# A change to a kernel

A Trainium2 kernel in raw Bass. Each change is traced through the code before it is run; then its result is given, and at the end why.

## The inputs

The reference program's inputs, by name, type and shape:

~~~text
L0_attn_hidden_states: float32 [4, 512, 256]
L0_attn_norm1_w: float32 [256]
L0_attn_in_proj_w: float32 [256, 1288]
L0_attn_conv_w: float32 [768, 4]
L0_attn_conv_b: float32 [768]
L0_attn_dt_bias: float32 [8]
L0_attn_A_log: float32 [8]
L0_attn_D_param: float32 [8]
L0_attn_mixer_norm_w: float32 [512]
L0_attn_out_proj_w: float32 [512, 256]
L0_attn_norm2_w: float32 [256]
L0_attn_gate_w: float32 [256, 704]
L0_attn_up_w: float32 [256, 704]
L0_attn_down_w: float32 [704, 256]
L0_ffn_gate_w: float32 [256, 8]
L0_ffn_w1: float32 [8, 256, 896]
L0_ffn_w2: float32 [8, 896, 256]
L0_ffn_w3: float32 [8, 256, 896]
~~~

## The kernel

This version passes the check below. Parts that the changes do not touch are left out, as marked.

~~~python
from contextlib import ExitStack
import numpy as np
import concourse.bass as bass
from concourse import mybir
P = 128
SEQS, SEQ = 4, 512
TOKENS = SEQS * SEQ
CH = SEQ // P
D = 256
KD = D // P
INNER = 512
HEADS, HD = 8, 64
STATE = 128
CONV = INNER + 2 * STATE
CB = CONV // P
TAPS = 4
PROJ = 2 * INNER + 2 * STATE + HEADS
INTER = 704
JB = -(-INTER // P)
REST = INTER - (JB - 1) * P
assert 2 * REST == P
E, TOP = 8, 2
M = 896
MB = M // P
SQ = 32
HALF = M // 2
TILES = TOKENS * TOP // P + E - 1
LIST = TOKENS // P
SLOT_TILES = E * LIST + TILES - E - LIST + 1
EXPERT = 2 * KD * M + MB * D
EARLY = 2
assert EARLY % 2 == 0 and E % 2 == 0 and TILES % 2 == 1
LN_EPS, RMS_EPS = 1e-5, 1e-6
SERIES = 8
F32 = mybir.dt.float32
I32 = mybir.dt.int32
ALU = mybir.AluOpType
ACT = mybir.ActivationFunctionType
AX = mybir.AxisListType.X
C_ID, C_UPTO, C_AFTER, C_BEFORE, C_ONES = 0, P, 2 * P, 3 * P, 4 * P
C_RANK = 5 * P
C_LISTS = C_RANK + E
C_FULL = C_LISTS + E
C_TILE = C_FULL + LIST
C_ROW = C_TILE + TILES
C_TOKEN = C_ROW + 1
C_POW = C_TOKEN + SEQS * CH
N_CONST = C_POW + 4
V_N1, V_MN, V_N2 = 0, KD, KD + 4
V_CW = V_N2 + KD
V_CB = V_CW + CB * TAPS
V_DTB = V_CB + CB
V_ALOG = V_DTB + HEADS
V_D = V_ALOG + HEADS
N_VEC = V_D + HEADS
# ... lines 56 to 74 left out
    def __init__(self, eng, sem, length):
        self.eng, self.sem, self.length = eng, sem, length
    def start(self, n):
        self.n, self.k = n, 0
    def then(self, ins):
        self.k += 1
        assert self.k <= self.length
        ins.then_inc(self.sem, 1)
        self.eng.wait_ge(self.sem, self.n * self.length + self.k)
    def end(self):
        assert self.k == self.length, (self.k, self.length)
def nth(n, per, k):
    return n * per + (k + 1)
def build(nc, hidden, vecs, consts, empty, in_proj, out_proj, gate_w, up_w, down_w,
          router_w, w1, w2, w3, out):
    xn_rows = nc.dram_tensor("xn_rows", [TOKENS + P, D], F32).ap()
    lists = nc.dram_tensor("lists", [SLOT_TILES * P, 2], F32).ap()
    ctx = ExitStack()
    with ctx:
        def sem(name):
            return ctx.enter_context(nc.semaphore(name))
        COLS = 53200
        big = ctx.enter_context(nc.sbuf_tensor("big", [P, COLS], F32))
        at = [EARLY * EXPERT]
        def cols(*shape):
            n = int(np.prod(shape))
            a = at[0]
            at[0] += n
            assert at[0] <= COLS, at[0]
            v = big[:, a:a + n]
            if len(shape) == 2:
                v = v.rearrange("p (a b) -> p a b", b=shape[1])
            if len(shape) == 3:
                v = v.rearrange("p (a b c) -> p a b c", b=shape[1], c=shape[2])
            return v
# ... lines 110 to 116 left out
        xdt = cols(2, INNER)
        xdtd = cols(2, INNER)
        xsd = cols(2, INNER)
        bg = cols(2, 2 * P)
        gm = cols(2, P)
        mda = cols(2, HEADS * P)
        em = cols(2, HEADS * P)
        yb = cols(2, INNER)
        yTs = cols(4, P)
        st = cols(INNER)
        ab = cols(D)
        junk_y = cols(INNER)
        SOON = at[0] // EXPERT
# ... lines 130 to 141 left out
        dec = cols(3, CH, HEADS)
        dtx, dta, dtu, dtd, dtr, dts, dts2, dtq, dtp, dtl, dtv, dA = (cols(CH, HEADS) for _ in range(12))
# ... lines 144 to 146 left out
        cur_mv = cols(CH, 2)
        st6b = cols(CH, 6)
        mv2 = cols(CH, 2)
        late_end = at[0]
        at[0] = E * EXPERT
        moe_small = at[0]
        xg = cols(2, KD * P)
# ... lines 154 to 191 left out
        tri_upto = cst[:, C_UPTO:C_UPTO + P]
        tri_after = cst[:, C_AFTER:C_AFTER + P]
# ... lines 194 to 197 left out
        ps = ctx.enter_context(nc.psum_tensor("ps", [P, 8 * 512], F32))
        def bank(k, n=1):
            return ps[:, k * 512:(k + n) * 512]
# ... lines 201 to 205 left out
        dt_ps, dt_taken, dt_abs, dt_exp, dA_ready, dec_ps, dec_taken = map(sem, ("dt_ps", "dt_taken", "dt_abs", "dt_exp", "dA_ready", "dec_ps", "dec_taken"))
        xbc_ps, tap_done, conv_taken, xc_ready = map(sem, ("xbc_ps", "tap_done", "conv_taken", "xc_ready"))
        z_ps, z_taken = map(sem, ("z_ps", "z_taken"))
        xs_ps, xs_taken, bg_ps, bg_taken, seg_ps, seg_taken = map(sem, ("xs_ps", "xs_taken", "bg_ps", "bg_taken", "seg_ps", "seg_taken"))
        mda_ready, xdt_ready, xdtd_ready, xsd_ready, em_ready = map(sem, ("mda_ready", "xdt_ready", "xdtd_ready", "xsd_ready", "em_ready"))
        off_ps, off_scaled, y_ps, y_taken, s_ps, s_taken, y3_ready, y4_ready, ssy_ready, ry_ready = map(sem, ("off_ps", "off_scaled", "y_ps", "y_taken", "s_ps", "s_taken", "y3_ready", "y4_ready", "ssy_ready", "ry_ready"))
        yT_ps, yT_taken, o_ps, o_taken, xh_ready, ssh_ready, rh_ready = map(sem, ("yT_ps", "yT_taken", "o_ps", "o_taken", "xh_ready", "ssh_ready", "rh_ready"))
        h2_ready, h2T_ps, h2T0_taken, h2T1_taken = map(sem, ("h2_ready", "h2T_ps", "h2T0_taken", "h2T1_taken"))
# ... lines 214 to 223 left out
        ALL = slice(0, CH)
        HALVES = ((SEQS - 1, slice(0, CH // 2)), (SEQS, slice(CH // 2, CH)))
        def over_seqs(eng, body):
            body(0, False, True)
            with eng.Fori(1, SEQS - 1) as b:
                body(b, True, True)
            body(SEQS - 1, True, False)
        block = ctx.enter_context(nc.Block())
        @block.sync
        def _(sp):
            xv = hidden.rearrange("(t p) d -> p t d", p=P)
            sp.dma_start(x[:, 0:CH, :], xv[:, 0:CH, :]).then_inc(x_first, 16)
            sp.dma_start(cst, consts).then_inc(small_in, 16)
            sp.dma_start(vec, vecs).then_inc(small_in, 16)
            sp.dma_start(win, in_proj.rearrange("(k p) n -> p k n", p=P)).then_inc(win_in, 16)
            sp.dma_start(wout, out_proj.rearrange("(k p) n -> p k n", p=P)).then_inc(wout_in, 16)
            sp.dma_start(x[:, CH:, :], xv[:, CH:, :]).then_inc(x_rest, 16)
            for w, full_part, half_part in ((gate_w, wgate, 0), (up_w, wup, REST)):
                w = w.rearrange("(k p) n -> p k n", p=P)
                sp.dma_start(full_part, w[:, :, 0:INTER - REST]).then_inc(rest_in, 16)
                sp.dma_start(wlast[:, :, half_part:half_part + REST], w[:, :, INTER - REST:INTER]).then_inc(rest_in, 16)
            sp.dma_start(wdown[:, 0:JB - 1, :], down_w[0:(JB - 1) * P, :].rearrange("(k p) n -> p k n", p=P)).then_inc(rest_in, 16)
            sp.dma_start(wdown[P - REST:P, JB - 1, :], down_w[(JB - 1) * P:INTER, :]).then_inc(rest_in, 16)
            sp.dma_start(wr, router_w.rearrange("(k p) n -> p k n", p=P)).then_inc(rest_in, 16)
            sp.dma_start(lists, empty).then_inc(lists_in, 16)
            sp.wait_ge(zeroed, 1)
            sp.dma_start(xn_rows[TOKENS:, :], zero).then_inc(pads_out, 16)
            sp.dma_start(out[TOKENS:, :], zero).then_inc(pads_out, 16)
            def load_expert(e, done):
                a = e * EXPERT
                for w, off in ((w1, 0), (w3, KD * M)):
                    sp.dma_start(big[:, a + off:a + off + KD * M].rearrange("p (k n) -> p k n", k=KD),
                                 w[e].rearrange("(k p) n -> p k n", p=P)).then_inc(done, 16)
                sp.dma_start(big[:, a + 2 * KD * M:a + EXPERT].rearrange("p (k n) -> p k n", k=MB),
                             w2[e].rearrange("(k p) n -> p k n", p=P)).then_inc(done, 16)
            def load_next(e):
                if e > EARLY:
                    sp.wait_ge(expert_in, 48 * (e - EARLY))
                load_expert(e, expert_in)
            for e in range(EARLY):
                load_expert(e, early_in)
            x1_rows = out[0:TOKENS, :].rearrange("(t p) d -> p t d", p=P)
            xn_tiles = xn_rows[0:TOKENS, :].rearrange("(t p) d -> p t d", p=P)
            def body(b, prev, nxt):
                sp.wait_ge(down_taken, nth(b, CH, CH - 1))
                sp.dma_start(x1_rows[:, bass.ds(b * CH, CH), :], x[:, bass.ds(b * CH, CH), :]).then_inc(x1_out, 16)
                sp.wait_ge(xn_ready, nth(b, 1, 0) if nxt else SEQS + 1)
                sp.dma_start(xn_tiles[:, bass.ds(b * CH, CH), :], xn).then_inc(xn_out, 16)
            body(0, False, True)
            with sp.Fori(1, SEQS - 1) as b:
                body(b, True, True)
            sp.wait_ge(o_taken, SEQS * CH)
            sp.wait_ge(ssy_ready, SEQS * CH)
            for e in range(EARLY, SOON):
                load_next(e)
            body(SEQS - 1, True, False)
            sp.wait_ge(x1_out, 16 * SEQS)
            sp.wait_ge(xn_out, 16 * SEQS)
            sp.wait_ge(lg_ps, SEQS + 1)
            sp.wait_ge(rec_out, 16 * CH * TOP * SEQS)
            sp.dma_start(rec0, lists[0:P, :]).then_inc(rec0_in, 16)
            for half in range(2):
                sp.wait_ge(xg_in[half], 16)
            for e in range(SOON, E):
                load_next(e)
            sp.wait_ge(pads_out, 32)
            sp.wait_ge(lists_in, 16)
        @block.tensor
        def _(pe):
            mm = nc.tensor.matmul
            def transposed(out_ap, in_ap, n=P):
                return nc.tensor.transpose(out_ap, in_ap, ident[0:n, 0:n])
# ... lines 296 to 301 left out
            def dt_(n):
                pe.wait_ge(hT0_taken, nth(n, 1, 0))
                pe.wait_ge(hT1_taken, nth(n, 1, 0))
                for t in range(CH):
                    for k in range(KD):
                        last = mm(bank(1)[:, t * HEADS:(t + 1) * HEADS], hT[:, k, t * P:(t + 1) * P],
                                  win[:, k, PROJ - HEADS:PROJ], start=(k == 0), stop=(k == KD - 1))
                last.then_inc(dt_ps, 1)
            def dec_(n):
                pe.wait_ge(dA_ready, nth(n, 1, 0))
                for i, tri in enumerate((tri_after, tri_upto, ones)):
                    last = mm(bank(1)[:, i * CH * HEADS:(i + 1) * CH * HEADS], tri,
                              dA.rearrange("p a b -> p (a b)"), start=True, stop=True)
                last.then_inc(dec_ps, 1)
            def xbc_(n, j):
                if j >= 2:
                    pe.wait_ge(conv_taken, nth(n, CB, j - 2))
                for k in range(KD):
                    last = mm(bank(4 + j % 2), win[:, k, INNER + j * P:INNER + (j + 1) * P], hT[:, k, :],
                              start=(k == 0), stop=(k == KD - 1))
                last.then_inc(xbc_ps, 1)
            def z_(b, t):
                if t >= 2:
                    pe.wait_ge(z_taken, nth(b, CH, t - 2))
                elif t == 1:
                    pe.wait_ge(dec_taken, nth(b, 1, 0))
                for k in range(KD):
                    last = mm(bank(t % 2), hT[:, k, t * P:(t + 1) * P], win[:, k, 0:INNER],
                              start=(k == 0), stop=(k == KD - 1))
                last.then_inc(z_ps, 1)
            def front(b, c, prev):
                l = slice(c * P, (c + 1) * P)
                if c == 0:
                    pe.wait_ge(xc_ready, nth(b, CB, CB - 1))
                    if prev:
                        pe.wait_ge(gate_taken, nth(b - 1, JB, JB - 3))
                        pe.wait_ge(up_taken, nth(b - 1, JB, JB - 3))
                else:
                    pe.wait_ge(xs_taken, nth(b, CH, c - 1))
                for j in range(4):
                    last = transposed(bank(2)[:, j * P:(j + 1) * P], xc[:, j, l])
                last.then_inc(xs_ps, 1)
                if c > 0:
                    pe.wait_ge(bg_taken, nth(b, CH, c - 1))
                transposed(bank(3)[:, 0:P], xc[:, 4, l])
                mm(bank(3)[:, P:2 * P], xc[:, 4, l], xc[:, 5, l], start=True, stop=True).then_inc(bg_ps, 1)
            def seg_(b, c, prev):
                pe.wait_ge(mda_ready, nth(b, CH, c))
                if c > 0:
                    pe.wait_ge(seg_taken, nth(b, CH, c - 1))
                else:
                    pe.wait_ge(conv_taken, nth(b, CB, CB - 1))
                for i in range(2):
                    last = mm(bank(4 + i), tri_after, mda[:, c % 2, i * 512:(i + 1) * 512], start=True, stop=True)
                last.then_inc(seg_ps, 1)
            def back(b, c, prev):
                l = slice(c * P, (c + 1) * P)
                if c == 0:
                    if prev:
                        pe.wait_ge(down_taken, b * CH)
                else:
                    pe.wait_ge(y_taken, nth(b, CH, c - 1))
                    pe.wait_ge(s_taken, nth(b, CH - 1, c - 1))
                    mm(bank(7), xc[:, 5, l], st, start=True, stop=True).then_inc(off_ps, 1)
                pe.wait_ge(em_ready, nth(b, CH, c))
                pe.wait_ge(xdt_ready, nth(b, CH, c))
                for hh in range(HEADS):
                    last = mm(bank(6)[:, hh * HD:(hh + 1) * HD], em[:, c % 2, hh * P:(hh + 1) * P],
                              xdt[:, c % 2, hh * HD:(hh + 1) * HD], start=True, stop=True)
                last.then_inc(y_ps, 1)
                if c < CH - 1:
                    pe.wait_ge(xdtd_ready, nth(b, CH - 1, c))
                    if c == 0 and not prev:
                        pe.wait_ge(z_taken, CH)
                    mm(bank(1), bg[:, c % 2, 0:P], xdtd[:, c % 2, :], start=True, stop=True).then_inc(s_ps, 1)
            def yT_(b, c):
                pe.wait_ge(y4_ready, nth(b, CH, c))
                if c > 0:
                    pe.wait_ge(o_taken, nth(b, CH, c - 1))
                for j in range(4):
                    last = transposed(bank(0)[:, j * P:(j + 1) * P], yb[:, c % 2, j * P:(j + 1) * P])
                last.then_inc(yT_ps, 1)
            def out_(b, c):
                pe.wait_ge(yT_taken, nth(b, CH, c))
                if isinstance(b, int) and b == 0 and c == 0:
                    pe.wait_ge(wout_scaled, 1)
                for k in range(4):
                    last = mm(bank(0)[:, 0:D], yTs[:, k, :], wout[:, k, :], start=(k == 0), stop=(k == 3))
                last.then_inc(o_ps, 1)
# ... lines 391 to 398 left out
            def logits(n, t, b):
                pe.wait_ge(xnT_taken, nth(n, CH, t))
                pe.wait_ge(bg_taken, nth(b, CH, min(t + 1, CH - 1)))
                for k in range(KD):
                    last = mm(bank(3)[:, D + t * E:D + (t + 1) * E], xnT[:, k, :], wr[:, k, :], start=(k == 0), stop=(k == KD - 1))
                if t == CH - 1:
                    last.then_inc(lg_ps, 1)
            def positions(n, ts=ALL):
                pe.wait_ge(sel_ready, nth(n, 1, 0))
                s = sel[:, ts, :].rearrange("p a b -> p (a b)")
                to = slice(ts.start * E, ts.stop * E)
                mm(bank(6)[:, to], tri_before, s, start=True, stop=True)
                mm(bank(6)[:, CH * E:][:, to], ones, s, start=True, stop=True).then_inc(pos_ps, 1)
# ... lines 412 to 428 left out
            def mlp_up(b, j, nxt):
                if isinstance(b, int) and b == 0 and j == 0:
                    pe.wait_ge(rest_in, 16 * 7)
                bk = 2 * (j % 2) if j < JB - 1 else 7
                if j == 0:
                    pe.wait_ge(h2T0_taken, nth(b, 1, 0))
                    pe.wait_ge(h2T1_taken, nth(b, 1, 0))
                    pe.wait_ge(o_taken, nth(b, CH, CH - 1))
                    if nxt:
                        pe.wait_ge(z_taken, nth(b + 1, CH, CH - 1))
                elif 2 <= j < JB - 1:
                    pe.wait_ge(gate_taken, nth(b, JB, j - 2))
                if j == JB - 1:
                    for k in range(KD):
                        last = mm(bank(bk), wlast[:, k, :], h2T[:, k, :], start=(k == 0), stop=(k == KD - 1))
                    last.then_inc(gate_ps, 1)
                    return
                for k in range(KD):
                    last = mm(bank(bk), wgate[:, k, j * P:(j + 1) * P], h2T[:, k, :], start=(k == 0), stop=(k == KD - 1))
                last.then_inc(gate_ps, 1)
                if j >= 2:
                    pe.wait_ge(up_taken, nth(b, JB, j - 2))
                for k in range(KD):
                    last = mm(bank(bk + 1), wup[:, k, j * P:(j + 1) * P], h2T[:, k, :], start=(k == 0), stop=(k == KD - 1))
                last.then_inc(up_ps, 1)
# ... lines 454 to 474 left out
            for t in range(CH):
                xbc_(0, t + 2)
                z_(0, t)
            seg_(0, 0, False)
            front(0, 0, False)
            def body(b, prev, nxt):
                for c in range(CH):
                    if c + 1 < CH:
                        seg_(b, c + 1, prev)
                    if prev and c > 0:
                        logits(b - 1, c - 1, b)
                    if c + 1 < CH:
# ... lines 487 to 500 left out
                if nxt:
                    pe.wait_ge(bg_taken, nth(b, CH, CH - 1))
                    hT_(b + 1)
                yT_(b, CH - 1)
                if nxt:
                    pe.wait_ge(s_taken, nth(b, CH - 1, CH - 2))
                    dt_(b + 1)
                    pe.wait_ge(seg_taken, nth(b, CH, CH - 1))
                    xbc_(b + 1, 0)
                out_(b, CH - 1)
                if nxt:
# ... lines 512 to 530 left out
                else:
                    pe.wait_ge(s_taken, nth(b, CH - 1, CH - 2))
                    pe.wait_ge(bg_taken, nth(b, CH, CH - 1))
                    pe.wait_ge(seg_taken, nth(b, CH, CH - 1))
                for j in range(JB):
                    mlp_up(b, j, nxt)
                    if prev and j == 1:
                        positions(b - 1)
                    if nxt and j == JB - 2:
                        seg_(b + 1, 0, True)
                if nxt:
                    front(b + 1, 0, True)
                for t in range(CH):
# ... lines 544 to 613 left out
        def _(act):
            A = nc.scalar.activation
            act.wait_ge(small_in, 32)
            A(aneg, vec[:, V_ALOG:V_ALOG + HEADS], ACT.Exp).then_inc(aneg_exp, 1)
            def hT0(n):
                act.wait_ge(hT_ps, nth(n, 2, 0))
                A(hT[:, 0, :], bank(2), ACT.Copy, scale=vec[:, V_N1:V_N1 + 1]).then_inc(hT0_taken, 1)
            def dt_e(n):
                act.wait_ge(dt_abs, nth(n, 1, 0))
                A(dtu, dta, ACT.Exp, scale=-1.0).then_inc(dt_exp, 1)
            def dec_e(n):
                act.wait_ge(dec_ps, nth(n, 1, 0))
                A(dec.rearrange("p a b c -> p (a b c)"), bank(1)[:, 0:3 * CH * HEADS], ACT.Exp).then_inc(dec_taken, 1)
            def tap(n, j):
                act.wait_ge(xbc_ps, nth(n, CB, j))
                w = V_CW + j * TAPS + TAPS - 1
                A(xc[:, j, :], bank(4 + j % 2), ACT.Identity, scale=vec[:, w:w + 1],
                  bias=vec[:, V_CB + j:V_CB + j + 1]).then_inc(tap_done, 1)
            def conv_silu(n, j):
                act.wait_ge(conv_taken, nth(n, CB, j))
                A(xc[:, j, :], xc[:, j, :], ACT.Silu).then_inc(xc_ready, 1)
            def decay(b, c):
                act.wait_ge(seg_ps, nth(b, CH, c))
                A(em[:, c % 2, :], bank(4, 2), ACT.Exp).then_inc(seg_taken, 1)
            def front(b, c):
                act.wait_ge(xs_ps, nth(b, CH, c))
                if not (isinstance(b, int) and b == 0 and c == 0):
                    act.wait_ge(xdt_ready, b * CH + c)
                    act.wait_ge(xsd_ready, b * CH + c)
                A(xs, bank(2), ACT.Copy).then_inc(xs_taken, 1)
                act.wait_ge(bg_ps, nth(b, CH, c))
                A(bg[:, c % 2, :], bank(3)[:, 0:2 * P], ACT.Copy).then_inc(bg_taken, 1)
            def x_D(b, c):
                act.wait_ge(xs_taken, nth(b, CH, c))
                if not (isinstance(b, int) and b == 0 and c < 2):
                    act.wait_ge(y_taken, b * CH + c - 1)
                for hh in range(HEADS):
                    q = slice(hh * HD, (hh + 1) * HD)
                    last = A(xsd[:, c % 2, q], xs[:, q], ACT.Copy, scale=vec[:, V_D + hh:V_D + hh + 1])
                last.then_inc(xsd_ready, 1)
            def z_silu(b, t):
                act.wait_ge(z_ps, nth(b, CH, t))
                A(sz[:, t, :], bank(t % 2), ACT.Silu).then_inc(z_taken, 1)
            def yT_copy(b, c):
                act.wait_ge(yT_ps, nth(b, CH, c))
                A(yTs.rearrange("p a b -> p (a b)"), bank(0), ACT.Copy).then_inc(yT_taken, 1)
            def xnT_copy(n, t):
                act.wait_ge(xnT_ps, nth(n, CH, t))
                A(xnT.rearrange("p k n -> p (k n)"), bank(2)[:, 0:D], ACT.Copy).then_inc(xnT_taken, 1)
            def logits_copy(n):
                act.wait_ge(lg_ps, nth(n, 1, 0))
                A(lg.rearrange("p a b -> p (a b)"), bank(3)[:, D:D + CH * E], ACT.Copy).then_inc(lg_taken, 1)
            def square_y(b, c):
                act.wait_ge(y4_ready, nth(b, CH, c))
# ... lines 668 to 686 left out
            conv_silu(0, CB - 1)
            decay(0, 0)
            front(0, 0)
            def body(b, prev, nxt):
                x_D(b, 0)
                for c in range(CH):
                    if c + 1 < CH:
                        decay(b, c + 1)
                        front(b, c + 1)
                    if c >= 1:
                        yT_copy(b, c - 1)
                    if prev:
                        xnT_copy(b - 1, c)
                    if c >= 1:
                        square_y(b, c - 1)
                    if c + 1 < CH:
                        x_D(b, c + 1)
                    if c >= 2:
                        square_h(b, c - 2)
                if prev:
                    logits_copy(b - 1)
                square_h(b, CH - 2)
                if nxt:
                    hT0(b + 1)
                yT_copy(b, CH - 1)
                if nxt:
                    dt_e(b + 1)
                if prev:
                    route_exp(b - 1)
                square_y(b, CH - 1)
                if nxt:
                    tap(b + 1, 0)
                    tap(b + 1, 1)
                square_h(b, CH - 1)
                if nxt:
                    dec_e(b + 1)
                    conv_silu(b + 1, 0)
                    z_silu(b + 1, 0)
                    z_silu(b + 1, 1)
                    tap(b + 1, 2)
                    conv_silu(b + 1, 1)
                    tap(b + 1, 3)
                    z_silu(b + 1, 2)
                    z_silu(b + 1, 3)
                act.wait_ge(h2T_ps, nth(b, 2, 0))
                A(h2T[:, 0, :], bank(6), ACT.Copy, scale=vec[:, V_N2:V_N2 + 1]).then_inc(h2T0_taken, 1)
                if nxt:
                    conv_silu(b + 1, 2)
                    tap(b + 1, 4)
                    conv_silu(b + 1, 3)
                    tap(b + 1, 5)
                for j in range(JB):
                    if nxt and j < 2:
                        conv_silu(b + 1, 4 + j)
                    act.wait_ge(gate_ps, nth(b, JB, j))
                    if j >= 2:
                        act.wait_ge(up_taken, nth(b, JB, j - 2))
                    src, dst = (slice(0, P), slice(0, P)) if j < JB - 1 else (slice(0, REST), slice(P - REST, P))
                    A(sg[dst, j % 2, :], bank(2 * (j % 2) if j < JB - 1 else 7)[src, :], ACT.Silu).then_inc(gate_taken, 1)
                    if nxt and j == JB - 2:
                        decay(b + 1, 0)
                if nxt:
                    front(b + 1, 0)
            over_seqs(act, body)
            for part, (n, ts) in enumerate(HALVES):
                q = slice(ts.start * P, ts.stop * P)
                act.wait_ge(xnT_ps, (SEQS - 1) * CH + 1 + part)
                A(h2T[:, :, q], bank(2, 2).rearrange("p (k n) -> p k n", k=KD)[:, :, q], ACT.Copy).then_inc(xnT_taken, 1)
                act.wait_ge(lg_ps, n + 1)
                A(lg[:, ts, :].rearrange("p a b -> p (a b)"), bank(4 + part)[:, ts.start * E:ts.stop * E], ACT.Copy).then_inc(lg_taken, 1)
                act.wait_ge(route_d, n + 1)
                A(re_[:, ts, :], rd[:, ts, :], ACT.Exp).then_inc(route_e, 1)
# ... lines 759 to 774 left out
        def _(v):
            V = nc.vector
            idle = cols(8)
            def pass_wait(k):
                V.memset(idle[:, k:k + 1], 0.0)
# ... lines 780 to 785 left out
            def ln1_stats(n):
                if isinstance(n, int) and n == 0:
                    v.wait_ge(x_first, 16)
                ln1.start(n)
                for t in range(CH):
                    last = V.bn_stats(st6[:, t, :], x[:, bass.ds(n * CH + t, 1), :].rearrange("p a d -> p (a d)"))
                ln1.then(last)
                pass_wait(0)
                for t in range(CH):
                    last = V.bn_aggr(mv[:, t, :], st6[:, t, :])
                ln1.then(last)
                ln1.end()
                V.tensor_scalar_add(ve, mv[:, :, 1], LN_EPS).then_inc(ln1_var, 1)
# ... lines 799 to 830 left out
            def conv_taps(n, j):
                conv.start(n * CB + j)
                v.wait_ge(tap_done, nth(n, CB, j))
                for s in range(1, TAPS):
                    w = V_CW + j * TAPS + TAPS - 1 - s
                    last = V.scalar_tensor_tensor(xc[:, j, s:SEQ], bank(4 + j % 2)[:, 0:SEQ - s], vec[:, w:w + 1],
                                                  xc[:, j, s:SEQ], ALU.mult, ALU.add)
                    if s < TAPS - 1:
                        conv.then(last)
                conv.end()
                last.then_inc(conv_taken, 1)
            def heads(a):
                return a.rearrange("p (h q) -> p h q", h=HEADS)
            def over_head(a, n=HD):
                return a.unsqueeze(2).to_broadcast([P, HEADS, n])
            def front(b, c):
                v.wait_ge(bg_taken, nth(b, CH, c))
                V.tensor_tensor(gm[:, c % 2, :], bg[:, c % 2, P:2 * P], tri_upto, ALU.mult).then_inc(gm_step, 1)
                v.wait_ge(gm_step, nth(b, CH, c))
                v.wait_ge(seg_taken, nth(b, CH, c))
                V.tensor_tensor(heads(em[:, c % 2, :]), heads(em[:, c % 2, :]),
                                gm[:, c % 2, :].unsqueeze(1).to_broadcast([P, HEADS, P]), ALU.mult).then_inc(em_ready, 1)
            def off(b, c):
                v.wait_ge(off_ps, nth(b, CH - 1, c - 1))
                V.tensor_tensor(heads(yb[:, c % 2, :]), heads(bank(7)), over_head(dec[:, 1, c, :]), ALU.mult).then_inc(off_scaled, 1)
                if c < CH - 1:
                    V.tensor_tensor(heads(st), heads(st), over_head(dec[:, 2, c, :]), ALU.mult).then_inc(s_step, 1)
            def y_(b, c):
                v.wait_ge(y_ps, nth(b, CH, c))
# ... lines 860 to 865 left out
            def state(b, c):
                if c == 0:
                    v.wait_ge(s_ps, nth(b, CH - 1, c))
                    V.tensor_copy(st, bank(1)).then_inc(s_taken, 1)
                elif c < CH - 1:
                    v.wait_ge(s_step, nth(b, CH - 2, c - 1))
                    v.wait_ge(s_ps, nth(b, CH - 1, c))
                    V.tensor_tensor(st, st, bank(1), ALU.add).then_inc(s_taken, 1)
            def decayed_x(b, c):
                v.wait_ge(xdt_ready, nth(b, CH, c))
                if c == 0:
                    v.wait_ge(dec_taken, nth(b, 1, 0))
                V.tensor_tensor(heads(xdtd[:, c % 2, :]), heads(xdt[:, c % 2, :]), over_head(dec[:, 0, c, :]), ALU.mult).then_inc(xdtd_ready, 1)
            def h1_(b, c):
                V.tensor_scalar(ab, x[:, bass.ds(b * CH + c, 1), :].rearrange("p a d -> p (a d)"),
                                cur_mv[:, c, 0:1], cur_rs[:, c:c + 1], ALU.subtract, ALU.mult).then_inc(a_step, 1)
                v.wait_ge(a_step, nth(b, CH, c))
                v.wait_ge(o_ps, nth(b, CH, c))
                v.wait_ge(ry_ready, nth(b, CH, c))
                V.scalar_tensor_tensor(h1[:, c, :], bank(0)[:, 0:D], ry[:, c:c + 1], ab, ALU.mult, ALU.add).then_inc(o_taken, 1)
                v.wait_ge(o_taken, nth(b, CH, c))
                xt = x[:, bass.ds(b * CH + c, 1), :].rearrange("p a d -> p (a d)")
                V.tensor_tensor(xt, xt, h1[:, c, :], ALU.add).then_inc(xh_ready, 1)
# ... lines 889 to 944 left out
            def add_mlp(b, t):
                xt = x[:, bass.ds(b * CH + t, 1), :].rearrange("p a d -> p (a d)")
                v.wait_ge(down_ps, nth(b, CH, t))
                V.tensor_tensor(xt, xt, bank(t % 2)[:, 0:D], ALU.add).then_inc(down_taken, 1)
                v.wait_ge(down_taken, nth(b, CH, t))
                pass_wait(1)
                V.bn_stats(st6b[:, t, :], xt).then_inc(ln2_step, 1)
            def ln2_stats(b, ts, bns, before=0):
                v.wait_ge(ln2_step, b * (CH + 1) + bns + before)
                pass_wait(2)
                for t in range(ts.start, ts.stop):
                    last = V.bn_aggr(mv2[:, t, :], st6b[:, t, :])
                last.then_inc(ln2_step, 1)
                v.wait_ge(ln2_step, b * (CH + 1) + bns + before + 1)
                V.tensor_scalar_add(ve2[:, ts], mv2[:, ts, 1], LN_EPS).then_inc(ln2_var, 1)
# ... lines 960 to 973 left out
                conv_taps(0, j)
            v.wait_ge(x_rest, 16)
            front(0, 0)
            decayed_x(0, 0)
            def body(b, prev, nxt):
                V.tensor_copy(cur_mv, mv)
                V.tensor_copy(cur_rs, rs).then_inc(cur_kept, 1)
# ... lines 981 to 983 left out
                for c in range(CH):
# ... lines 985 to 991 left out
                    state(b, c)
                    if c > 0:
                        h1_(b, c - 1)
                    if c + 1 < CH - 1:
                        decayed_x(b, c + 1)
                    if nxt and c == 0:
                        ln1_stats(b + 1)
                    if nxt and c == 2:
# ... lines 1000 to 1036 left out
                if nxt:
                    front(b + 1, 0)
                    for t in range(CH):
                        add_mlp(b, t)
                        if t == 1:
                            decayed_x(b + 1, 0)
                    ln2_stats(b, ALL, CH)
                else:
                    for part, (n, ts) in enumerate(HALVES):
# ... lines 1046 to 1108 left out
        @block.gpsimd
        def _(g):
            G = nc.gpsimd
            idle = cols(8)
            def pass_wait(k):
                G.tensor_tensor(idle[:, k:k + 1], half[:, 0:1], half[:, 0:1], ALU.add)
            half = cst[:, C_POW:C_POW + 4]
            g_ln1 = Steps(g, pool_ln1, 4)
            def heads(a):
                return a.rearrange("p (h q) -> p h q", h=HEADS)
            def over_head(a, n=HD):
                return a.unsqueeze(2).to_broadcast([P, HEADS, n])
# ... lines 1121 to 1130 left out
                g_ln1.then(G.tensor_tensor(t4b, t4a, half, ALU.pow))
                g_ln1.end()
                G.tensor_tensor(rr, rs, t4b, ALU.mult).then_inc(ln1_r, 1)
            def masked_dA(n, c):
                g.wait_ge(dA_ready, nth(n, 1, 0))
                if not (isinstance(n, int) and n == 0 and c < 2):
                    g.wait_ge(seg_ps, n * CH + c - 1)
                G.tensor_tensor(heads(mda[:, c % 2, :]), tri_upto.unsqueeze(1).to_broadcast([P, HEADS, P]),
                                over_head(dA[:, c, :], P), ALU.mult).then_inc(mda_ready, 1)
            def scaled_x(b, c):
                g.wait_ge(xs_taken, nth(b, CH, c))
                G.tensor_tensor(heads(xdt[:, c % 2, :]), heads(xs), over_head(dtv[:, c, :]), ALU.mult).then_inc(xdt_ready, 1)
            def plus_x_D(b, c):
                g.wait_ge(xsd_ready, nth(b, CH, c))
                g.wait_ge(off_scaled, nth(b, CH - 1, c - 1))
                G.tensor_tensor(yb[:, c % 2, :], yb[:, c % 2, :], xsd[:, c % 2, :], ALU.add).then_inc(y3_ready, 1)
            def gated(b, c):
                g.wait_ge(y_taken, nth(b, CH, c))
# ... lines 1149 to 1151 left out
            def scale_y(b, c):
                g.wait_ge(ssy_ready, nth(b, CH, c))
                pass_wait(1)
                G.tensor_scalar(vy[:, c:c + 1], ssy[:, c:c + 1], 1.0 / INNER, RMS_EPS, ALU.mult, ALU.add).then_inc(pool_ry, 1)
                g.wait_ge(pool_ry, nth(b, CH + 1, c))
                G.tensor_tensor(ry[:, c:c + 1], vy[:, c:c + 1], half[:, 0:1], ALU.pow).then_inc(ry_ready, 1)
            def scatter(n, ts=ALL, slots=slot, recs=rec):
                g.wait_ge(lists_in, 16)
                g.wait_ge(rec_ready, nth(n, 1, 0))
                if not isinstance(n, int):
                    pass_wait(2)
                for t in range(ts.start, ts.stop):
                    for k in range(TOP):
                        G.indirect_dma_start(lists, bass.IndirectOffsetOnAxis(ap=slots[:, t, k:k + 1], axis=0),
                                             recs[:, t, k, :], None).then_inc(rec_out, 16)
# ... lines 1167 to 1169 left out
            for k in range(4):
                last = G.tensor_tensor(wout[:, k, :], wout[:, k, :], vec[:, V_MN + k:V_MN + k + 1].to_broadcast([P, D]), ALU.mult)
            last.then_inc(wout_scaled, 1)
            masked_dA(0, 0)
            masked_dA(0, 1)
            scaled_x(0, 0)
            def body(b, prev, nxt):
                for c in range(CH):
                    if c + 2 < CH:
                        masked_dA(b, c + 2)
                    if c + 1 < CH:
                        scaled_x(b, c + 1)
                    if c > 0:
                        plus_x_D(b, c)
                        scale_y(b, c - 1)
                    gated(b, c)
                    if nxt and c == 1:
                        ln1_scale(b + 1)
                    if nxt and c == 2:
                        rms_scale(b + 1)
                scale_y(b, CH - 1)
                g.wait_ge(ssh_ready, nth(b, CH, CH - 1))
                pass_wait(3)
                G.tensor_scalar(vh, ssh, 1.0 / D, RMS_EPS, ALU.mult, ALU.add).then_inc(pool_ry, 1)
                g.wait_ge(pool_ry, nth(b, CH + 1, CH))
                G.tensor_tensor(rh, vh, half, ALU.pow).then_inc(rh_ready, 1)
                if nxt:
                    masked_dA(b + 1, 0)
                    masked_dA(b + 1, 1)
                if prev:
                    scatter(b - 1)
                if nxt:
                    scaled_x(b + 1, 0)
                for n, ts in ([(b, ALL)] if nxt else HALVES):
                    g.wait_ge(ln2_var, nth(n, 1, 0))
                    G.tensor_tensor(rs2[:, ts], ve2[:, ts], half[:, ts], ALU.pow).then_inc(ln2_r, 1)
            over_seqs(g, body)
# ... lines 1207 to 1255 left out
_VECTORS = ("L0_attn_norm1_w", "L0_attn_mixer_norm_w", "L0_attn_norm2_w")
def kernel(**inputs):
# ... lines 1258 to 1260 left out
    def down_partitions(v):
        return v.reshape(-1, P).T
# ... lines 1263 to 1278 left out
    args = [nc.dram_tensor(k, v.shape, mybir.dt.from_np(v.dtype), kind="ExternalInput").ap() for k, v in arrays.items()]
    out = nc.dram_tensor("out_rows", (TOKENS + P, D), F32, kind="ExternalOutput").ap()
# ... lines 1281 to 1284 left out
~~~

## The check

Each version is built for the chip and then run in the instruction-level simulator with its race detector on. The run must end, and the outputs must be finite and agree with the reference within bounds. A version can fail by a data race, a semaphore race, a deadlock, NaN or inf, wrong values, a read of memory that it has not written, or a refusal by the build. The simulator fills memory that was never written with NaN and refuses most reads of bytes that still belong to an earlier tile. The race detector takes semaphore waits and drains, with what follows from them, as order. Queue order serves between TensorE's matmuls and transposes, except in the row-tile case below; on another engine it does not order a compute instruction's write after an earlier compute instruction's read, whatever the distance. It also counts as data races, when nothing orders them, two engines on one PSUM bank and 32-partition quadrant, reads included; two matmuls from different row tiles of one tiling mode into one bank and quadrant; and two Pool instructions in which different Q7 cores both read or both write the same 16 partitions, the cores being counted from each operand's start partition. A wait on an engine's compute instruction covers its earlier compute instructions. Most reads of SBUF or PSUM bytes last written under another tensor's name are refused, padding included.

## Change 1, to the kernel above

~~~diff
--- before.py
+++ after.py
@@ -89,6 +89,7 @@
           router_w, w1, w2, w3, out):
     xn_rows = nc.dram_tensor("xn_rows", [TOKENS + P, D], F32).ap()
     lists = nc.dram_tensor("lists", [SLOT_TILES * P, 2], F32).ap()
+    cum_rows = nc.dram_tensor("cum_rows", [CH * HEADS, P], F32).ap()
     ctx = ExitStack()
     with ctx:
         def sem(name):
@@ -119,8 +120,7 @@
         xsd = cols(2, INNER)
         bg = cols(2, 2 * P)
         gm = cols(2, P)
-        mda = cols(2, HEADS * P)
-        em = cols(2, HEADS * P)
+        em = cols(CH, HEADS * P)
         yb = cols(2, INNER)
         yTs = cols(4, P)
         st = cols(INNER)
@@ -147,6 +147,8 @@
         cur_mv = cols(CH, 2)
         st6b = cols(CH, 6)
         mv2 = cols(CH, 2)
+        cums = cols(CH, HEADS)
+        cumT = cols(P)
         late_end = at[0]
         at[0] = E * EXPERT
         moe_small = at[0]
@@ -206,8 +208,10 @@
         dt_ps, dt_taken, dt_abs, dt_exp, dA_ready, dec_ps, dec_taken = map(sem, ("dt_ps", "dt_taken", "dt_abs", "dt_exp", "dA_ready", "dec_ps", "dec_taken"))
         xbc_ps, tap_done, conv_taken, xc_ready = map(sem, ("xbc_ps", "tap_done", "conv_taken", "xc_ready"))
         z_ps, z_taken = map(sem, ("z_ps", "z_taken"))
-        xs_ps, xs_taken, bg_ps, bg_taken, seg_ps, seg_taken = map(sem, ("xs_ps", "xs_taken", "bg_ps", "bg_taken", "seg_ps", "seg_taken"))
-        mda_ready, xdt_ready, xdtd_ready, xsd_ready, em_ready = map(sem, ("mda_ready", "xdt_ready", "xdtd_ready", "xsd_ready", "em_ready"))
+        xs_ps, xs_taken, bg_ps, bg_taken = map(sem, ("xs_ps", "xs_taken", "bg_ps", "bg_taken"))
+        cumT_taken, cums_taken, cum_out, apart_ready, decays = map(sem, ("cumT_taken", "cums_taken", "cum_out", "apart_ready", "decays"))
+        cum_in = tuple(map(sem, ("cum0_in", "cum1_in", "cum2_in", "cum3_in")))
+        xdt_ready, xdtd_ready, xsd_ready, em_ready = map(sem, ("xdt_ready", "xdtd_ready", "xsd_ready", "em_ready"))
         off_ps, off_scaled, y_ps, y_taken, s_ps, s_taken, y3_ready, y4_ready, ssy_ready, ry_ready = map(sem, ("off_ps", "off_scaled", "y_ps", "y_taken", "s_ps", "s_taken", "y3_ready", "y4_ready", "ssy_ready", "ry_ready"))
         yT_ps, yT_taken, o_ps, o_taken, xh_ready, ssh_ready, rh_ready = map(sem, ("yT_ps", "yT_taken", "o_ps", "o_taken", "xh_ready", "ssh_ready", "rh_ready"))
         h2_ready, h2T_ps, h2T0_taken, h2T1_taken = map(sem, ("h2_ready", "h2T_ps", "h2T0_taken", "h2T1_taken"))
@@ -260,11 +264,23 @@
                 if e > EARLY:
                     sp.wait_ge(expert_in, 48 * (e - EARLY))
                 load_expert(e, expert_in)
+            def spread(n):
+                sp.wait_ge(cumT_taken, nth(n, 1, 0))
+                if not (isinstance(n, int) and n == 0):
+                    sp.wait_ge(y_ps, n * CH)
+                sp.dma_start(cum_rows, cumT[0:CH * HEADS, :]).then_inc(cum_out, 16)
+                sp.wait_ge(cum_out, nth(n, 16, 15))
+                for c in range(CH):
+                    sp.dma_start(em[:, c, :].unsqueeze(1),
+                                 cum_rows[c * HEADS:(c + 1) * HEADS, :].rearrange("(o h) l -> o (h l)", o=1).unsqueeze(0).to_broadcast([P, 1, HEADS * P])).then_inc(cum_in[c], 16)
+            spread(0)
             for e in range(EARLY):
                 load_expert(e, early_in)
             x1_rows = out[0:TOKENS, :].rearrange("(t p) d -> p t d", p=P)
             xn_tiles = xn_rows[0:TOKENS, :].rearrange("(t p) d -> p t d", p=P)
             def body(b, prev, nxt):
+                if nxt:
+                    spread(b + 1)
                 sp.wait_ge(down_taken, nth(b, CH, CH - 1))
                 sp.dma_start(x1_rows[:, bass.ds(b * CH, CH), :], x[:, bass.ds(b * CH, CH), :]).then_inc(x1_out, 16)
                 sp.wait_ge(xn_ready, nth(b, 1, 0) if nxt else SEQS + 1)
@@ -312,7 +328,7 @@
                 for i, tri in enumerate((tri_after, tri_upto, ones)):
                     last = mm(bank(1)[:, i * CH * HEADS:(i + 1) * CH * HEADS], tri,
                               dA.rearrange("p a b -> p (a b)"), start=True, stop=True)
-                last.then_inc(dec_ps, 1)
+                mm(bank(1)[0:CH * HEADS, P:2 * P], dA.rearrange("p a b -> p (a b)"), tri_upto, start=True, stop=True).then_inc(dec_ps, 1)
             def xbc_(n, j):
                 if j >= 2:
                     pe.wait_ge(conv_taken, nth(n, CB, j - 2))
@@ -345,15 +361,6 @@
                     pe.wait_ge(bg_taken, nth(b, CH, c - 1))
                 transposed(bank(3)[:, 0:P], xc[:, 4, l])
                 mm(bank(3)[:, P:2 * P], xc[:, 4, l], xc[:, 5, l], start=True, stop=True).then_inc(bg_ps, 1)
-            def seg_(b, c, prev):
-                pe.wait_ge(mda_ready, nth(b, CH, c))
-                if c > 0:
-                    pe.wait_ge(seg_taken, nth(b, CH, c - 1))
-                else:
-                    pe.wait_ge(conv_taken, nth(b, CB, CB - 1))
-                for i in range(2):
-                    last = mm(bank(4 + i), tri_after, mda[:, c % 2, i * 512:(i + 1) * 512], start=True, stop=True)
-                last.then_inc(seg_ps, 1)
             def back(b, c, prev):
                 l = slice(c * P, (c + 1) * P)
                 if c == 0:
@@ -366,7 +373,7 @@
                 pe.wait_ge(em_ready, nth(b, CH, c))
                 pe.wait_ge(xdt_ready, nth(b, CH, c))
                 for hh in range(HEADS):
-                    last = mm(bank(6)[:, hh * HD:(hh + 1) * HD], em[:, c % 2, hh * P:(hh + 1) * P],
+                    last = mm(bank(6)[:, hh * HD:(hh + 1) * HD], em[:, c, hh * P:(hh + 1) * P],
                               xdt[:, c % 2, hh * HD:(hh + 1) * HD], start=True, stop=True)
                 last.then_inc(y_ps, 1)
                 if c < CH - 1:
@@ -376,13 +383,13 @@
                     mm(bank(1), bg[:, c % 2, 0:P], xdtd[:, c % 2, :], start=True, stop=True).then_inc(s_ps, 1)
             def yT_(b, c):
                 pe.wait_ge(y4_ready, nth(b, CH, c))
-                if c > 0:
-                    pe.wait_ge(o_taken, nth(b, CH, c - 1))
                 for j in range(4):
-                    last = transposed(bank(0)[:, j * P:(j + 1) * P], yb[:, c % 2, j * P:(j + 1) * P])
+                    last = transposed(bank(5)[:, j * P:(j + 1) * P], yb[:, c % 2, j * P:(j + 1) * P])
                 last.then_inc(yT_ps, 1)
             def out_(b, c):
                 pe.wait_ge(yT_taken, nth(b, CH, c))
+                if c > 0:
+                    pe.wait_ge(o_taken, nth(b, CH, c - 1))
                 if isinstance(b, int) and b == 0 and c == 0:
                     pe.wait_ge(wout_scaled, 1)
                 for k in range(4):
@@ -475,12 +482,9 @@
             for t in range(CH):
                 xbc_(0, t + 2)
                 z_(0, t)
-            seg_(0, 0, False)
             front(0, 0, False)
             def body(b, prev, nxt):
                 for c in range(CH):
-                    if c + 1 < CH:
-                        seg_(b, c + 1, prev)
                     if prev and c > 0:
                         logits(b - 1, c - 1, b)
                     if c + 1 < CH:
@@ -505,7 +509,6 @@
                 if nxt:
                     pe.wait_ge(s_taken, nth(b, CH - 1, CH - 2))
                     dt_(b + 1)
-                    pe.wait_ge(seg_taken, nth(b, CH, CH - 1))
                     xbc_(b + 1, 0)
                 out_(b, CH - 1)
                 if nxt:
@@ -531,13 +534,10 @@
                 else:
                     pe.wait_ge(s_taken, nth(b, CH - 1, CH - 2))
                     pe.wait_ge(bg_taken, nth(b, CH, CH - 1))
-                    pe.wait_ge(seg_taken, nth(b, CH, CH - 1))
                 for j in range(JB):
                     mlp_up(b, j, nxt)
                     if prev and j == 1:
                         positions(b - 1)
-                    if nxt and j == JB - 2:
-                        seg_(b + 1, 0, True)
                 if nxt:
                     front(b + 1, 0, True)
                 for t in range(CH):
@@ -623,6 +623,8 @@
                 A(dtu, dta, ACT.Exp, scale=-1.0).then_inc(dt_exp, 1)
             def dec_e(n):
                 act.wait_ge(dec_ps, nth(n, 1, 0))
+                A(cumT[0:CH * HEADS, :], bank(1)[0:CH * HEADS, P:2 * P], ACT.Copy).then_inc(cumT_taken, 1)
+                A(cums.rearrange("p a b -> p (a b)"), bank(1)[:, CH * HEADS:2 * CH * HEADS], ACT.Copy).then_inc(cums_taken, 1)
                 A(dec.rearrange("p a b c -> p (a b c)"), bank(1)[:, 0:3 * CH * HEADS], ACT.Exp).then_inc(dec_taken, 1)
             def tap(n, j):
                 act.wait_ge(xbc_ps, nth(n, CB, j))
@@ -633,8 +635,8 @@
                 act.wait_ge(conv_taken, nth(n, CB, j))
                 A(xc[:, j, :], xc[:, j, :], ACT.Silu).then_inc(xc_ready, 1)
             def decay(b, c):
-                act.wait_ge(seg_ps, nth(b, CH, c))
-                A(em[:, c % 2, :], bank(4, 2), ACT.Exp).then_inc(seg_taken, 1)
+                act.wait_ge(apart_ready, nth(b, CH, c))
+                A(em[:, c, :], em[:, c, :], ACT.Exp).then_inc(decays, 1)
             def front(b, c):
                 act.wait_ge(xs_ps, nth(b, CH, c))
                 if not (isinstance(b, int) and b == 0 and c == 0):
@@ -656,7 +658,7 @@
                 A(sz[:, t, :], bank(t % 2), ACT.Silu).then_inc(z_taken, 1)
             def yT_copy(b, c):
                 act.wait_ge(yT_ps, nth(b, CH, c))
-                A(yTs.rearrange("p a b -> p (a b)"), bank(0), ACT.Copy).then_inc(yT_taken, 1)
+                A(yTs.rearrange("p a b -> p (a b)"), bank(5), ACT.Copy).then_inc(yT_taken, 1)
             def xnT_copy(n, t):
                 act.wait_ge(xnT_ps, nth(n, CH, t))
                 A(xnT.rearrange("p k n -> p (k n)"), bank(2)[:, 0:D], ACT.Copy).then_inc(xnT_taken, 1)
@@ -687,11 +689,12 @@
             conv_silu(0, CB - 1)
             decay(0, 0)
             front(0, 0)
+            for c in range(1, CH):
+                decay(0, c)
             def body(b, prev, nxt):
                 x_D(b, 0)
                 for c in range(CH):
                     if c + 1 < CH:
-                        decay(b, c + 1)
                         front(b, c + 1)
                     if c >= 1:
                         yT_copy(b, c - 1)
@@ -743,10 +746,11 @@
                         act.wait_ge(up_taken, nth(b, JB, j - 2))
                     src, dst = (slice(0, P), slice(0, P)) if j < JB - 1 else (slice(0, REST), slice(P - REST, P))
                     A(sg[dst, j % 2, :], bank(2 * (j % 2) if j < JB - 1 else 7)[src, :], ACT.Silu).then_inc(gate_taken, 1)
-                    if nxt and j == JB - 2:
-                        decay(b + 1, 0)
-                if nxt:
+                if nxt:
+                    decay(b + 1, 0)
                     front(b + 1, 0)
+                    for c in range(1, CH):
+                        decay(b + 1, c)
             over_seqs(act, body)
             for part, (n, ts) in enumerate(HALVES):
                 q = slice(ts.start * P, ts.stop * P)
@@ -847,9 +851,9 @@
                 v.wait_ge(bg_taken, nth(b, CH, c))
                 V.tensor_tensor(gm[:, c % 2, :], bg[:, c % 2, P:2 * P], tri_upto, ALU.mult).then_inc(gm_step, 1)
                 v.wait_ge(gm_step, nth(b, CH, c))
-                v.wait_ge(seg_taken, nth(b, CH, c))
-                V.tensor_tensor(heads(em[:, c % 2, :]), heads(em[:, c % 2, :]),
-                                gm[:, c % 2, :].unsqueeze(1).to_broadcast([P, HEADS, P]), ALU.mult).then_inc(em_ready, 1)
+                v.wait_ge(decays, nth(b, CH, c))
+                V.scalar_tensor_tensor(heads(em[:, c, :]), heads(em[:, c, :]), 1.0,
+                                       gm[:, c % 2, :].unsqueeze(1).to_broadcast([P, HEADS, P]), ALU.min, ALU.mult).then_inc(em_ready, 1)
             def off(b, c):
                 v.wait_ge(off_ps, nth(b, CH - 1, c - 1))
                 V.tensor_tensor(heads(yb[:, c % 2, :]), heads(bank(7)), over_head(dec[:, 1, c, :]), ALU.mult).then_inc(off_scaled, 1)
@@ -871,11 +875,6 @@
                     v.wait_ge(s_step, nth(b, CH - 2, c - 1))
                     v.wait_ge(s_ps, nth(b, CH - 1, c))
                     V.tensor_tensor(st, st, bank(1), ALU.add).then_inc(s_taken, 1)
-            def decayed_x(b, c):
-                v.wait_ge(xdt_ready, nth(b, CH, c))
-                if c == 0:
-                    v.wait_ge(dec_taken, nth(b, 1, 0))
-                V.tensor_tensor(heads(xdtd[:, c % 2, :]), heads(xdt[:, c % 2, :]), over_head(dec[:, 0, c, :]), ALU.mult).then_inc(xdtd_ready, 1)
             def h1_(b, c):
                 V.tensor_scalar(ab, x[:, bass.ds(b * CH + c, 1), :].rearrange("p a d -> p (a d)"),
                                 cur_mv[:, c, 0:1], cur_rs[:, c:c + 1], ALU.subtract, ALU.mult).then_inc(a_step, 1)
@@ -974,7 +973,6 @@
                 conv_taps(0, j)
             v.wait_ge(x_rest, 16)
             front(0, 0)
-            decayed_x(0, 0)
             def body(b, prev, nxt):
                 V.tensor_copy(cur_mv, mv)
                 V.tensor_copy(cur_rs, rs).then_inc(cur_kept, 1)
@@ -992,8 +990,6 @@
                     state(b, c)
                     if c > 0:
                         h1_(b, c - 1)
-                    if c + 1 < CH - 1:
-                        decayed_x(b, c + 1)
                     if nxt and c == 0:
                         ln1_stats(b + 1)
                     if nxt and c == 2:
@@ -1038,8 +1034,6 @@
                     front(b + 1, 0)
                     for t in range(CH):
                         add_mlp(b, t)
-                        if t == 1:
-                            decayed_x(b + 1, 0)
                     ln2_stats(b, ALL, CH)
                 else:
                     for part, (n, ts) in enumerate(HALVES):
@@ -1131,15 +1125,18 @@
                 g_ln1.then(G.tensor_tensor(t4b, t4a, half, ALU.pow))
                 g_ln1.end()
                 G.tensor_tensor(rr, rs, t4b, ALU.mult).then_inc(ln1_r, 1)
-            def masked_dA(n, c):
-                g.wait_ge(dA_ready, nth(n, 1, 0))
-                if not (isinstance(n, int) and n == 0 and c < 2):
-                    g.wait_ge(seg_ps, n * CH + c - 1)
-                G.tensor_tensor(heads(mda[:, c % 2, :]), tri_upto.unsqueeze(1).to_broadcast([P, HEADS, P]),
-                                over_head(dA[:, c, :], P), ALU.mult).then_inc(mda_ready, 1)
+            def apart(n, c):
+                g.wait_ge(cums_taken, nth(n, 1, 0))
+                g.wait_ge(cum_in[c], nth(n, 16, 15))
+                G.tensor_tensor(heads(em[:, c, :]), heads(em[:, c, :]), over_head(cums[:, c, :], P), ALU.subtract).then_inc(apart_ready, 1)
             def scaled_x(b, c):
                 g.wait_ge(xs_taken, nth(b, CH, c))
                 G.tensor_tensor(heads(xdt[:, c % 2, :]), heads(xs), over_head(dtv[:, c, :]), ALU.mult).then_inc(xdt_ready, 1)
+            def decayed_x(b, c):
+                g.wait_ge(xdt_ready, nth(b, CH, c))
+                if c == 0:
+                    g.wait_ge(dec_taken, nth(b, 1, 0))
+                G.tensor_tensor(heads(xdtd[:, c % 2, :]), heads(xdt[:, c % 2, :]), over_head(dec[:, 0, c, :]), ALU.mult).then_inc(xdtd_ready, 1)
             def plus_x_D(b, c):
                 g.wait_ge(xsd_ready, nth(b, CH, c))
                 g.wait_ge(off_scaled, nth(b, CH - 1, c - 1))
@@ -1170,15 +1167,16 @@
             for k in range(4):
                 last = G.tensor_tensor(wout[:, k, :], wout[:, k, :], vec[:, V_MN + k:V_MN + k + 1].to_broadcast([P, D]), ALU.mult)
             last.then_inc(wout_scaled, 1)
-            masked_dA(0, 0)
-            masked_dA(0, 1)
+            for c in range(CH):
+                apart(0, c)
             scaled_x(0, 0)
+            decayed_x(0, 0)
             def body(b, prev, nxt):
                 for c in range(CH):
-                    if c + 2 < CH:
-                        masked_dA(b, c + 2)
                     if c + 1 < CH:
                         scaled_x(b, c + 1)
+                    if c + 1 < CH - 1:
+                        decayed_x(b, c + 1)
                     if c > 0:
                         plus_x_D(b, c)
                         scale_y(b, c - 1)
@@ -1194,12 +1192,13 @@
                 g.wait_ge(pool_ry, nth(b, CH + 1, CH))
                 G.tensor_tensor(rh, vh, half, ALU.pow).then_inc(rh_ready, 1)
                 if nxt:
-                    masked_dA(b + 1, 0)
-                    masked_dA(b + 1, 1)
+                    for c in range(CH):
+                        apart(b + 1, c)
                 if prev:
                     scatter(b - 1)
                 if nxt:
                     scaled_x(b + 1, 0)
+                    decayed_x(b + 1, 0)
                 for n, ts in ([(b, ALL)] if nxt else HALVES):
                     g.wait_ge(ln2_var, nth(n, 1, 0))
                     G.tensor_tensor(rs2[:, ts], ve2[:, ts], half[:, ts], ALU.pow).then_inc(ln2_r, 1)
~~~

### Trace

1. Hunks in order.
 - DRAM `cum_rows` [32,128] is new. `mda` is gone and `em` becomes `cols(CH, HEADS * P)`. `cums` (32 columns) and `cumT` (128) are new.
 - Semaphores `seg_ps`, `seg_taken`, `mda_ready` go. `cumT_taken`, `cums_taken`, `cum_out`, `apart_ready`, `decays` and four `cum_in` come.
 - SP: `spread(0)` before the early experts, `spread(b + 1)` at the head of `body`.
 - PE: `dec_` gains a matmul into bank 1, partitions 0:32, columns 128:256. `seg_` and its waits go. `yT_` moves to bank 5, and the `o_taken` wait moves to `out_`.
 - Act: `dec_e` makes two more copies; `decay` becomes an in-place exp on `em`, four per sequence; `yT_copy` reads bank 5.
 - V: `front` uses min then mult; `decayed_x` leaves.
 - Pool: `apart` replaces `masked_dA`; `decayed_x` arrives.

2. Arithmetic. Before, entry (s, l) was the sum of dA over t with s < t <= l. The new matmul has stationary dA [128,32] and moving `tri_upto`, so row c*8+h, column l holds cum_l. `cums` copies bank 1 columns 32:64, `tri_upto` against dA, giving cum_s on partition s. `apart` subtracts: cum_l - cum_s, equal to the old value for l >= s. For l < s the old value was 0; the new one is positive and its exp may be large.

3. Does that half do damage? V computes `ALU.min` with 1.0, then multiplies by `gm`, which is 0 there. An infinite exp becomes 1, then 0, so no NaN forms and the output stays finite. Whether exp overflows depends on input values not printed: it takes a total decay in one 128-token chunk of about 88. That is an open risk only if an intermediate inf counts.

4. Shapes of the broadcast. The source is `cum_rows[8c:8c+8]` as [1,1024], then [1,1,1024], broadcast to [128,1,1024]; the destination `em[:, c, :].unsqueeze(1)` is [128,1,1024]. Row order (h l) matches `heads(em)`. A source may repeat in a DMA, per the Trainium skill's DMA page. The PSUM output is 128 fp32 columns in one bank, clear of columns 0:96. `start=True` clears bits in that quadrant, but no accumulation group is open there, and each later one begins with its own `start`. Pool reads no PSUM: `cums`, `dec`, `xdt` are all SBUF.

5. Space. `mda` plus `em` was 2*1024 + 2*1024 = 4096 columns and `em` is now 4*1024 = 4096, so `SOON` does not move. The late block grows 160 columns; its total lies partly in left-out lines.

6. Is the DMA chain ordered? SP waits `cumT_taken` n+1, writes `cum_rows`, waits `cum_out` at 16(n+1), then issues four loads on separate semaphores. For n=0 the values are 1, 16, 16; n=1: 2, 32, 32; n=3: 4, 64, 64. Each `cum_in[c]` has one DMA per sequence, so no other increment of the same sequence meets the wait.

7. Reuse of `cumT`, `cums` and `cum_rows`. Act's `dec_e(n+1)` follows `decay(n, 3)`, which waited for the fourth `apart_ready`, hence for all four `cum_in` and the reads of `cums`. `cum_rows` is rewritten only after `cumT_taken` n+2, behind the same chain. Closed.

8. Reuse of `em`. `spread(n)` waits `y_ps` at n*CH, e.g. 4 for n=1, 12 for n=3. Every y matmul of the previous sequence waited `em_ready`, which follows the V write and `decays`. All earlier accesses are covered.

9. Is bank 5 free for `yT_(b, 0)`? `front(b,0)` on PE waits `xc_ready` for block 5, and `conv_silu` waited `conv_taken` 6(b+1), so V's last read of bank 5 is behind it. That also covers bank 4 for `xbc_(b + 1, 0)`, where the `seg_taken` wait went. For `yT_(b, c)` against `yT_copy(b, c-1)`: `out_(b, c-1)` waits `yT_taken`, and the old wait of `yT_` on `o_taken` c-1 required that `out_` to precede it. At the turn, printed lines give `yT_`, `dt_`, `xbc_(b+1,0)` on bank 4, then `out_`. Block 1 on bank 5 appears only after `out_`, in left-out lines.

10. Bank 0: `out_(b,c)` waits `o_taken` c-1 for c > 0. For c=0, `yT_taken` comes from Act after its z reads, and `back(b,0)` waited `down_taken` b*4. Closed.

11. `decayed_x` left V along with its `dec_taken` wait, yet `off` on V still reads `dec[:, 1, c, :]`. Is it unordered? V's `front(b,0)` waits `decays` 4b+1, an Act instruction after `dec_e(b)`. A wait covers earlier Act work, so `dec` is written. The next write of `dec` waits `dec_ps`, and PE waited `xdtd_ready` for c=2 before it, covering Pool's reads.

12. Pool's write to `xdtd[0]` at c=2 against the s matmul of c=0. `y_taken` does not cover it, since that matmul follows `y_ps`. `scaled_x(b,2)` just before waits `xs_taken` 4b+3, from Act after `xs_ps` of c=2, from PE after `back(b,0)` as far as the loop shape shows (the `back` call is left out). The same chain orders Pool's rewrite of `xdt[0]` after Pool's own read of it, because PE waited `xdtd_ready` first. All operands start at partition 0, so Q7 cores keep to their partitions.

13. `gm` and `bg` reuse: Act's `front(b,2)` follows `bg_ps` of c=2, after `back(b,0)` waited `em_ready`. That covers V's read of `gm[0]` and the reads of `bg[0]`.

14. Deadlock at the start? Act's `decay(0,0)` needs `apart(0,0)`, which needs `spread(0)`, which needs `cumT_taken` from the earlier `dec_e(0)`. Pool runs all four `apart` calls before `scaled_x(0,0)`, so it does not need Act's `front` first. No cycle.

15. Deadlock in the loop? SP performs `spread(b+1)` before waiting `down_taken` b, and V needs `decays` of b+1 before `add_mlp(b)`, so this order is the needed one. `dec_e(b+1)` precedes the MLP on Act. Pool's `apart(b+1,*)` sits after `rh_ready` and before `scatter(b-1)`, and nothing in `spread(b+1)` needs that scatter. The last body makes no spread: four per semaphore in all.

16. Expert loads over `em` and `xdtd`: SP waits `o_taken` 16 and `ssy_ready` 16, behind every y and s matmul of the last sequence.

17. Weighing. No printed line leaves a race or a cycle. The riskiest new access is Pool's `decayed_x(b,2)` into `xdtd[0]`, closed by `g.wait_ge(xs_taken, nth(b, CH, c))` in `scaled_x`. What remains is possible overflow in the masked half, defused by `ALU.min`, and left-out lines. The version is expected to pass.

Verdict before the run: it passes the check (chance of passing: 80 in 100).

### Result

The version produced NaN or inf.

~~~text
NonfiniteError: dt.float32@big_set+25872:[[53200, 128], [1, 1024]]_acted has 14404 nonfinite elements, 10.9893798828125%
~~~

## Trying a fix

Step 3 found this. `_acted`, 1024 columns from column 25872, 128 rows, matches `decay`'s in-place exp on one `em[:, c, :]`. The 14404 nonfinite elements, 10.989%, are consistent with masked-half overflow. `ALU.min` comes too late; the clamp belongs before exp.

~~~diff
--- before.py
+++ after.py
@@ -1129,5 +1129,8 @@
                 g.wait_ge(cums_taken, nth(n, 1, 0))
                 g.wait_ge(cum_in[c], nth(n, 16, 15))
-                G.tensor_tensor(heads(em[:, c, :]), heads(em[:, c, :]), over_head(cums[:, c, :], P), ALU.subtract).then_inc(apart_ready, 1)
+                for hh in range(HEADS):
+                    q = slice(hh * P, (hh + 1) * P)
+                    last = G.tensor_scalar(em[:, c, q], em[:, c, q], cums[:, c, hh:hh + 1], 0.0, ALU.subtract, ALU.min)
+                last.then_inc(apart_ready, 1)
             def scaled_x(b, c):
                 g.wait_ge(xs_taken, nth(b, CH, c))
~~~

Each head's difference is capped at 0 before `decay`, so exp stays in 0 to 1; entries with l >= s need no positive value. The eight Pool instructions touch disjoint columns, all start at partition 0, and one increment on the last covers them, so counts and space stay. Risks are a build refusal of a pointer scalar with an immediate on Pool, rounding in the difference of two cumulative sums, and a race in left-out lines that the NaN stop hid. Chance of passing: 80 in 100.

The patched version passed the check.

The run bears out that clamping the exponent ahead of `decay` removes the overflow, and it settles the forecast's three risks for this check; the patched version was not run on a chip. The patch cures the fault and keeps the change whole. It gives up a single Pool instruction per chunk for eight. V's `ALU.min` with 1.0 is now redundant. The same cap could also stand in a second Pool instruction after the subtraction, ordered by a wait.

## Why change 1 failed

The deciding rule is the check's: it lists NaN or inf as a failure of its own, beside wrong values, and the run shows it applied to an intermediate tile in `big`. Before the change, `masked_dA` multiplied by `tri_upto` ahead of the matmul and the matmul itself took `tri_after`, so the exponent was 0 in the masked half and at most 0 elsewhere.

By the code's arithmetic min(inf, 1) = 1, and `gm` holds 0 there. On that reading only the checker objects.

The trace in hindsight. Step 3 had the value right and the judgement wrong: it followed the inf past `ALU.min`, found a finite product, and left "an open risk only if an intermediate inf counts". The check lists "NaN or inf" among the failures without limiting it to the outputs, so that condition should have been taken as met. Step 17 repeated the slip with "defused by `ALU.min`".

The input magnitudes are not printed. Still, a mean decay of about 0.7 per token over 127 tokens is enough, and a `min` with 1.0 placed after an `Exp` shows that large results were expected. Step 2 noted that the old value there was 0, but no step named it as lost protection for the exp.

The trace named no second fault, and the patched version passed without mending one.

To carry over. When a change replaces masked sums by a difference of cumulative sums, check the sign of the exponent in the masked half at the Exp instruction itself. A clamp or zero mask applied after the exp does not satisfy a check that rejects inf on the way.
